# A change to a kernel

A Trainium2 kernel in Tile for eight cores. Each change is traced through the code before it is run; then its result is given, and at the end why.

## The inputs

From the reference program:

~~~python
kernel_name = 'mk_early_fusion_d1_tok_img768_r4_755968'
~~~

The reference program's inputs, by name, type and shape, before any split over the cores:

~~~text
x: bfloat16 [32, 64, 64, 3]
txt: bfloat16 [32, 32, 192]
L0_tok_W: bfloat16 [768, 192]
L0_tok_b: bfloat16 [192]
L0_tok_pos_emb: bfloat16 [16, 192]
L0_attn_Wq: bfloat16 [192, 192]
L0_attn_bq: bfloat16 [192]
L0_attn_Wk: bfloat16 [192, 192]
L0_attn_bk: bfloat16 [192]
L0_attn_Wv: bfloat16 [192, 192]
L0_attn_bv: bfloat16 [192]
L0_attn_Wo: bfloat16 [192, 192]
L0_attn_bo: bfloat16 [192]
L0_ffn_gate_w: bfloat16 [8, 192]
L0_ffn_w13: bfloat16 [8, 1024, 192]
L0_ffn_w2: bfloat16 [8, 192, 512]
L0_ffn_norm_w: bfloat16 [8, 192]
~~~

## The kernel

This version passes the check below.

~~~python
import numpy as np
import ml_dtypes
from concourse import mybir, bass
F32 = mybir.dt.float32
BF = mybir.dt.bfloat16
HF = mybir.dt.float16
U32 = mybir.dt.uint32
ALU = mybir.AluOpType
ACT = mybir.ActivationFunctionType
AX = mybir.AxisListType
CORES = ("core_a", "core_b", "hbm")
NEG = -1.0e30
def input_shard_spec():
    return {
        "x": (CORES, None, None, None),
        "txt": (CORES, None, None),
        "L0_ffn_w13": (CORES, None, None),
        "L0_ffn_w2": (CORES, None, None),
        "L0_ffn_norm_w": (CORES, None),
    }
def _consts():
    bf = ml_dtypes.bfloat16
    where = {}
    parts = []
    pos = [0]
    def add(name, arr, dt):
        n = arr.shape[1]
        a = np.zeros((128, n + (n % 2 if dt is not np.float32 else 0)), np.float32)
        a[: arr.shape[0], :n] = arr
        raw = np.ascontiguousarray(a.astype(dt)).view(np.float32)
        where[name] = (pos[0], raw.shape[1], n, dt)
        pos[0] += raw.shape[1]
        parts.append(raw)
    p = np.arange(96)
    inv = 1.0 / 10000.0 ** (np.arange(96, dtype=np.float32) * 2.0 / 192)
    ang = np.arange(48, dtype=np.float32)[:, None] * inv[None, :]
    cos, sin = np.cos(ang), np.sin(ang)
    cT = np.zeros((96, 2, 192), np.float32)
    sT = np.zeros((96, 2, 192), np.float32)
    for t in range(2):
        s = 2 * (p % 24) + t
        cT[:, t, 0::2] = cos[s]
        cT[:, t, 1::2] = cos[s]
        sT[:, t, 0::2] = -sin[s]
        sT[:, t, 1::2] = sin[s]
    add("identf", np.eye(96), np.float32)
    add("cos", cT.reshape(96, 384), np.float32)
    add("sin", sT.reshape(96, 384), np.float32)
    add("identh", np.eye(112), np.float16)
    idd = np.zeros((96, 112))
    idd[0:48, 0:48] = np.eye(48)
    idd[0:48, 64:112] = np.eye(48)
    add("identdup", idd, bf)
    q = np.arange(48)
    add("mask", np.where(q[None, :] > q[:, None], NEG, 0.0), bf)
    add("strict", (p[:, None] < p[None, :]).astype(np.float32), bf)
    add("incl", (p[:, None] <= p[None, :]).astype(np.float32), bf)
    add("ones", np.ones((96, 96)), bf)
    add("iota8", np.tile(np.arange(8.0), (96, 1)), np.float32)
    big = np.concatenate(parts, 1)
    sel = np.zeros((128, 2, 96))
    for b in range(4):
        for i in range(8):
            for t in range(2):
                sel[2 * i + t, t, b * 24 + i] = 1
                sel[16, t, b * 24 + i] = 1
    first = np.concatenate([np.eye(128), sel.reshape(128, 192)], 1).astype(bf)
    selt = np.zeros((8, 96, 8), np.float32)
    for pid in range(8):
        selt[pid, :, :pid] = 1.0
    return big, where, first, selt
def kernel(tc, ins, outs):
    nc = tc.nc
    out = outs[0]
    groups = [list(range(8))]
    big_np, where, first_np, selt_np = _consts()
    big_d = nc.inline_tensor(big_np, name="big_const")
    first_d = nc.inline_tensor(first_np, name="first_const")
    selt_d = nc.inline_tensor(selt_np, name="selt_const")
    V, A, G, T, S = nc.vector, nc.scalar, nc.gpsimd, nc.tensor, nc.sync
    with (
        tc.sbuf_pool(name="sb", bufs=1) as sb,
        tc.sbuf_pool(name="wk", bufs=3) as wk,
        tc.psum_pool(name="ph", bufs=1) as ph,
        tc.psum_pool(name="pb", bufs=5) as pb,
        tc.psum_pool(name="pw", bufs=2) as pw,
    ):
        def big(shape, dt=F32, name="big"):
            return pb.tile(shape, dt, tag="big", name=name)
        A.preload_act_table_set("natural_log_exp_and_others")
        xs = sb.tile([128, 384], BF, name="xs")
        S.dma_start(out=xs[:], in_=ins["x"][:].flatten().rearrange("(p f) -> p f", p=128))
        cf = sb.tile([128, 320], BF, name="cf")
        A.dma_start(out=cf[:], in_=first_d[:])
        tokw = sb.tile([96, 8, 192], BF, name="tokw")
        tokwd = ins["L0_tok_W"].rearrange("(j r) n -> r j n", r=96)
        S.dma_start(out=tokw[:, 0:4], in_=tokwd[:, 0:4])
        A.dma_start(out=tokw[:, 4:8], in_=tokwd[:, 4:8])
        wq = sb.tile([97, 2, 4, 192], BF, name="wq")
        for n, nm in enumerate(["q", "k", "v", "o"]):
            (S if n % 2 == 0 else A).dma_start(out=wq[0:96, :, n, :], in_=ins["L0_attn_W" + nm].rearrange("(c r) n -> r c n", r=96))
        cst = sb.tile([128, big_np.shape[1]], F32, name="cst")
        S.dma_start(out=cst[:], in_=big_d[:])
        w13n = sb.tile([128, 2, 4, 192], BF, name="w13n")
        A.dma_start(out=w13n[:], in_=ins["L0_ffn_w13"][0].rearrange("(f p c) d -> p f c d", f=2, c=4))
        w2n = sb.tile([96, 2, 512], BF, name="w2n")
        S.dma_start(out=w2n[:], in_=ins["L0_ffn_w2"][0].rearrange("(c r) h -> r c h", r=96))
        base = sb.tile([96, 2, 192], BF, name="base")
        V.memset(base[:], 0.0)
        posb = sb.tile([17, 192], BF, name="posb")
        G.dma_start(out=posb[0:16], in_=ins["L0_tok_pos_emb"][:])
        G.dma_start(out=posb[16:17], in_=ins["L0_tok_b"][:].unsqueeze(0))
        for b in range(4):
            G.dma_start(out=base[b * 24 + 8 : b * 24 + 24].rearrange("p t d -> p (t d)"),
                        in_=ins["txt"][b].rearrange("(i t) d -> i (t d)", t=2))
        for n, nm in enumerate(["q", "k", "v", "o"]):
            G.dma_start(out=wq[96:97, 1, n, :], in_=ins["L0_attn_b" + nm][:].unsqueeze(0))
        nw = sb.tile([96, 2], BF, name="nw")
        G.dma_start(out=nw[:], in_=ins["L0_ffn_norm_w"][0].rearrange("(c r) -> r c", r=96))
        gwn = sb.tile([8, 192], BF, name="gwn")
        G.dma_start(out=gwn[:], in_=ins["L0_ffn_gate_w"][:])
        selr = sb.tile([96, 8], F32, name="selr")
        pid = nc.gpsimd.partition_id()
        G.dma_start(out=selr[:], in_=selt_d[bass.ds(pid, 1)].squeeze(0))
        def C(name, p0, p1):
            o, w, n, dt = where[name]
            ap = cst[p0:p1, o : o + w]
            if dt is np.float16:
                ap = ap.bitcast(HF)
            elif dt is not np.float32:
                ap = ap.bitcast(BF)
            return ap[:, 0:n]
        ident = cf[:, 0:128]
        identh = C("identh", 0, 112)
        identf = C("identf", 0, 96)
        epsb = sb.tile([96, 1], F32, name="epsb")
        V.memset(epsb[:], 1e-5)
        xte = sb.tile([96, 8, 2, 4, 24], BF, name="xte")
        V.memset(xte[:], 0.0)
        hnT = sb.tile([97, 2, 192], HF, name="hnT")
        V.memset(hnT[96:97], 1.0)
        hnL = sb.tile([96, 2, 192], HF, name="hnL")
        oT = sb.tile([97, 2, 192], HF, name="oT")
        V.memset(oT[96:97], 1.0)
        qk = [sb.tile([96, 2, 12, 4, 16], HF, name=f"qk{t}") for t in range(2)]
        for t in range(2):
            V.memset(qk[t][:, :, :, 3, :], 0.0)
        v2 = sb.tile([128, 4, 6, 34], HF, name="v2")
        V.memset(v2[:], 0.0)
        V.memset(v2[0:48, :, :, 16], 1.0)
        V.memset(v2[64:112, :, :, 33], 1.0)
        Pm = [sb.tile([112, 12, 64], HF, name=f"Pm{p}") for p in range(2)]
        for p in range(2):
            V.memset(Pm[p][:, :, 48:64], 0.0)
        G.tensor_scalar(out=wq[0:96, :, 0, :], in0=wq[0:96, :, 0, :], scalar1=0.25, scalar2=None, op0=ALU.mult)
        G.tensor_scalar(out=wq[96:97, 1, 0, :], in0=wq[96:97, 1, 0, :], scalar1=0.25, scalar2=None, op0=ALU.mult)
        xv = sb.tile([128, 4, 2, 48], BF, name="xv")
        V.tensor_copy(out=xv[:], in_=xs[:].rearrange("p (a w f) -> p w a f", a=2, w=4))
        xT = big([96, 4, 128], BF, "xT")
        for w in range(4):
            T.transpose(xT[:, w, :], xv[:, w].rearrange("p a f -> p (a f)"), ident)
        for w in range(4):
            o = xte[:, :, w % 2, :, :].rearrange("p j b (h u) -> p j b h u", u=2)[:, :, :, 0:4, w // 2]
            i = xT[:, w, :].rearrange("p (b h j) -> p j b h", b=4, h=4)
            if w % 2 == 0:
                V.tensor_copy(out=o, in_=i)
            else:
                A.copy(out=o, in_=i)
        H = ph.tile([96, 2, 192], F32, name="H")
        ps = cf[0:17, 128:320].rearrange("p (t q) -> p t q", t=2)
        T.matmul(H[:], lhsT=ident[0:96, 0:96], rhs=base[:], start=True, stop=False, skip_group_check=True)
        for t in range(2):
            T.matmul(H[:, t, :], lhsT=ps[:, t, :], rhs=posb[:], start=False, stop=False, skip_group_check=True)
            for j in range(8):
                T.matmul(H[:, t, :], lhsT=xte[:, j, t].rearrange("p b i -> p (b i)"), rhs=tokw[:, j, :], start=False, stop=(j == 7), skip_group_check=True)
        def ln_stats(name):
            st = sb.tile([96, 2, 6], F32, name=name + "st")
            mv = sb.tile([96, 2, 2], F32, name=name + "mv")
            for t in range(2):
                V.bn_stats(out=st[:, t], in_=H[:, t])
            for t in range(2):
                V.bn_aggr(out=mv[:, t], in_=st[:, t])
            return mv
        mv1 = ln_stats("a")
        lnv1 = sb.tile([96, 2], F32, name="lnv1")
        rs1 = sb.tile([96, 2], F32, name="rs1")
        A.activation(out=lnv1[:], in_=mv1[:, :, 1], func=ACT.Ln, bias=epsb[:])
        A.activation(out=rs1[:], in_=lnv1[:], func=ACT.Exp, scale=-0.5)
        hn = sb.tile([96, 2, 192], F32, name="hn")
        hp = big([96, 2, 2, 96], F32, "hp")
        for t in range(2):
            V.tensor_scalar(out=hn[:, t], in0=H[:, t], scalar1=mv1[:, t, 0:1], scalar2=rs1[:, t : t + 1], op0=ALU.subtract, op1=ALU.mult)
            for c in range(2):
                T.transpose(hp[:, c, t, :], hn[:, t, c * 96 : c * 96 + 96], identf)
        for t in range(2):
            hi = hnT[0:96].rearrange("p c (q t) -> p c t q", t=2)[:, :, t]
            lo = hnL[:].rearrange("p c (q t) -> p c t q", t=2)[:, :, t]
            A.copy(out=hi, in_=hp[:, :, t])
            V.tensor_tensor(out=lo, in0=hp[:, :, t], in1=hi, op=ALU.subtract)
        qs = sb.tile([128, 6, 192], HF, name="qs")
        ks = sb.tile([128, 6, 192], HF, name="ks")
        for t in range(2):
            a = big([96, 2, 96, 2], F32, "a")
            af = a[:].rearrange("p n i u -> p (n i u)")
            for i, (src, c) in enumerate([(hnT, 0), (hnL, 0), (hnL, 1), (hnT, 1)]):
                kk = 97 if i == 3 else 96
                T.matmul(af, lhsT=src[0:kk, c].rearrange("p (q t) -> p t q", t=2)[:, t, :], rhs=wq[0:kk, c, 0:2, :], start=(i == 0), stop=(i == 3))
            t1 = wk.tile([96, 2, 96, 2], F32, name="t1")
            t2 = wk.tile([96, 2, 96, 2], F32, name="t2")
            cs = C("cos", 0, 96).rearrange("p (t i u) -> p t i u", t=2, u=2)[:, t]
            sn = C("sin", 0, 96).rearrange("p (t i u) -> p t i u", t=2, u=2)[:, t]
            V.tensor_tensor(out=t1[:].rearrange("p n i u -> p n (i u)"), in0=a[:].rearrange("p n i u -> p n (i u)"),
                            in1=cs.rearrange("p i u -> p (i u)").unsqueeze(1).to_broadcast([96, 2, 192]), op=ALU.mult)
            for u in range(2):
                V.tensor_tensor(out=t2[:, :, :, u], in0=a[:, :, :, 1 - u], in1=sn[:, :, u].unsqueeze(1).to_broadcast([96, 2, 96]), op=ALU.mult)
            r = wk.tile([96, 2, 12, 16], F32, name="r")
            V.tensor_tensor(out=r[:].rearrange("p n h d -> p (n h d)"), in0=t1[:].rearrange("p n i u -> p (n i u)"), in1=t2[:].rearrange("p n i u -> p (n i u)"), op=ALU.add)
            hl = qk[t]
            A.copy(out=hl[:, :, :, 0, :], in_=r[:])
            G.tensor_copy(out=hl[:, 0, :, 2, :], in_=hl[:, 0, :, 0, :])
            G.tensor_copy(out=hl[:, 1, :, 1, :], in_=hl[:, 1, :, 0, :])
            V.tensor_tensor(out=hl[:, 0, :, 1, :], in0=r[:, 0], in1=hl[:, 0, :, 0, :], op=ALU.subtract)
            V.tensor_tensor(out=hl[:, 1, :, 2, :], in0=r[:, 1], in1=hl[:, 1, :, 0, :], op=ALU.subtract)
            for n, dst in enumerate([qs, ks]):
                tp = big([128, 6, 96], HF, "tp")
                for g in range(6):
                    T.transpose(tp[:, g, :], hl[:, n, 2 * g : 2 * g + 2].rearrange("p h s d -> p (h s d)"), identh[0:96, 0:96])
                o = dst[:].rearrange("p g (q t) -> p g t q", t=2)[:, :, t]
                (V.tensor_copy if n == 0 else A.copy)(out=o, in_=tp[:])
        vp = big([112, 4, 96], F32, "vp")
        for b in range(4):
            for par in range(2):
                for c in range(2):
                    kk = 96 + c
                    T.matmul(vp[64 * par : 64 * par + 48, b, :], lhsT=hnT[0:kk, c, b * 48 : b * 48 + 48],
                             rhs=wq[0:kk, c, 2, :].rearrange("p (g u d) -> p u g d", u=2, d=16)[:, par], start=(c == 0), stop=(c == 1))
        for par in range(2):
            A.copy(out=v2[64 * par : 64 * par + 48, :, :, 17 * par : 17 * par + 16], in_=vp[64 * par : 64 * par + 48].rearrange("p b (g d) -> p b g d", d=16))
        identdup = C("identdup", 0, 96)
        maskb = C("mask", 0, 96).unsqueeze(1).to_broadcast([96, 6, 48])
        for p in range(2):
            sc = [big([112, 6, 48], F32, "s") for _ in range(2)]
            for par in range(2):
                T.matmul(sc[par][:], lhsT=identdup, rhs=maskb, start=True, stop=False, skip_group_check=True)
            for par in range(2):
                for bb in range(2):
                    b = 2 * p + bb
                    for g in range(6):
                        T.matmul(sc[par][64 * bb : 64 * bb + 48, g, :], lhsT=qs[64 * par : 64 * par + 64, g, b * 48 : b * 48 + 48],
                                 rhs=ks[64 * par : 64 * par + 64, g, b * 48 : b * 48 + 48], start=False, stop=True, skip_group_check=True)
                mn = wk.tile([112, 6], F32, name="mn")
                V.tensor_reduce(out=mn[:], in_=sc[par][:], axis=AX.X, op=ALU.max, negate=True)
                for g in range(6):
                    A.activation(out=Pm[p][:, 2 * g + par, 0:48], in_=sc[par][:, g, :], func=ACT.Exp, bias=mn[:, g : g + 1])
            pt = big([128, 6, 112], HF, "pt")
            for g in range(6):
                T.transpose(pt[:, g, :], Pm[p][:, 2 * g : 2 * g + 2, :].rearrange("p h k -> p (h k)"), identh)
            PT = wk.tile([128, 6, 112], HF, name="PT")
            V.tensor_copy(out=PT[:, 0:3], in_=pt[:, 0:3])
            A.copy(out=PT[:, 3:6], in_=pt[:, 3:6])
            o = big([112, 12, 17], F32, "o")
            for g in range(6):
                for bb in range(2):
                    mm = 64 if bb == 0 else 48
                    T.matmul(o[64 * bb : 64 * bb + mm, 2 * g : 2 * g + 2, :], lhsT=PT[:, g, 64 * bb : 64 * bb + mm], rhs=v2[:, 2 * p + bb, g, :], start=True, stop=True)
            rec = wk.tile([112, 12], F32, name="rec")
            V.reciprocal(out=rec[:], in_=o[:, :, 16])
            on = wk.tile([112, 12, 16], HF, name="on")
            V.tensor_tensor(out=on[:], in0=o[:, :, 0:16], in1=rec[:].unsqueeze(2).to_broadcast([112, 12, 16]), op=ALU.mult)
            po = big([96, 2, 112], HF, "po")
            for c in range(2):
                T.transpose(po[:, c, :], on[:, 6 * c : 6 * c + 6, :].rearrange("p h d -> p (h d)"), identh)
            for bb in range(2):
                b = 2 * p + bb
                (V.tensor_copy if bb == 0 else A.copy)(out=oT[0:96, :, b * 48 : b * 48 + 48], in_=po[:, :, 64 * bb : 64 * bb + 48])
        nwf = sb.tile([96, 2], F32, name="nwf")
        wm13 = sb.tile([96, 2, 1024], BF, name="wm13")
        wm2 = sb.tile([128, 768], BF, name="wm2")
        wall13 = sb.tile([96, 8, 2048], BF, name="wall13")
        wall2 = sb.tile([128, 8, 768], BF, name="wall2")
        with tc.high_priority():
            V.tensor_copy(out=nwf[:], in_=nw[:])
            for c in range(2):
                pA = pw.tile([96, 8, 128], BF, tag="w", name="pA")
                for f in range(8):
                    T.transpose(pA[:, f, :], w13n[:, f // 4, f % 4, c * 96 : c * 96 + 96], ident)
                A.activation(out=wm13[:, c], in_=pA[:].rearrange("p f n -> p (f n)"), func=ACT.Copy, scale=nwf[:, c : c + 1])
            pC = pw.tile([128, 4, 192], BF, tag="w", name="pC")
            for c in range(4):
                for d in range(2):
                    T.transpose(pC[:, c, d * 96 : d * 96 + 96], w2n[:, d, :].rearrange("p (h c) -> p h c", c=4)[:, :, c], ident[0:96, 0:96])
            A.copy(out=wm2[:], in_=pC[:].rearrange("p c n -> p (c n)"))
            with tc.collective(replica_groups=groups, shared_outs=[wall13[:], wall2[:]], sems=2) as cc:
                inc = cc.remote_dma_broadcast_einops(wall13[:], wm13[:].rearrange("p c n -> p (c n)"), remote_sem=cc.sems[0], repeat="R p c -> S p R c")
                inc2 = cc.remote_dma_broadcast_einops(wall2[:], wm2[:], remote_sem=cc.sems[1], repeat="R p c -> S p R c")
                cc.wait_inc(cc.sems[0], inc, acquire=[wall13[:]])
                cc.wait_inc(cc.sems[1], inc2, acquire=[wall2[:]])
        pG = pw.tile([96, 2, 8], BF, tag="w", name="pG")
        for c in range(2):
            T.transpose(pG[:, c, :], gwn[:, c * 96 : c * 96 + 96], ident[0:8, 0:8])
        gT = sb.tile([96, 2, 8], F32, name="gT")
        V.tensor_copy(out=gT[:], in_=pG[:])
        for t in range(2):
            for c in range(2):
                kk = 96 + c
                T.matmul(H[:, t, :], lhsT=oT[0:kk, c].rearrange("p (q t) -> p t q", t=2)[:, t, :], rhs=wq[0:kk, c, 3, :], start=False, stop=(c == 1), skip_group_check=True)
        mv2 = ln_stats("b")
        vv = sb.tile([96, 2, 2], F32, name="vv")
        V.tensor_scalar(out=vv[:, 0], in0=mv2[:, :, 1], scalar1=1.0 + 2.5e-7, scalar2=2.5e-12, op0=ALU.mult, op1=ALU.add)
        V.tensor_scalar(out=vv[:, 1], in0=mv2[:, :, 1], scalar1=1e-5, scalar2=None, op0=ALU.add)
        lv = sb.tile([96, 2, 2], F32, name="lv")
        A.activation(out=lv[:], in_=vv[:], func=ACT.Ln)
        zs = sb.tile([96, 2], F32, name="zs")
        A.activation(out=zs[:], in_=lv[:, 0], func=ACT.Exp, scale=-0.5)
        dl = sb.tile([96, 2], F32, name="dl")
        G.tensor_tensor(out=dl[:], in0=lv[:, 0], in1=lv[:, 1], op=ALU.subtract)
        ir = sb.tile([96, 2], F32, name="ir")
        A.activation(out=ir[:], in_=dl[:], func=ACT.Exp, scale=0.5)
        hir = sb.tile([96, 2], F32, name="hir")
        G.tensor_scalar(out=hir[:], in0=ir[:], scalar1=0.5, scalar2=None, op0=ALU.mult)
        z = sb.tile([96, 2, 192], F32, name="z")
        for t in range(2):
            V.tensor_scalar(out=z[:, t], in0=H[:, t], scalar1=mv2[:, t, 0:1], scalar2=zs[:, t : t + 1], op0=ALU.subtract, op1=ALU.mult)
        zp = big([96, 2, 2, 96], F32, "zp")
        for t in range(2):
            for c in range(2):
                T.transpose(zp[:, c, t, :], z[:, t, c * 96 : c * 96 + 96], identf)
        zb = sb.tile([96, 2, 192], BF, name="zb")
        V.tensor_copy(out=zb[:], in_=zp[:].rearrange("p k t q -> p k (t q)"))
        zf = sb.tile([96, 2, 192], F32, name="zf")
        V.tensor_copy(out=zf[:], in_=zp[:].rearrange("p k t q -> p k (t q)"))
        m8 = sb.tile([96, 2, 8], F32, name="m8")
        i8 = sb.tile([96, 2, 8], U32, name="i8")
        lg = big([96, 2, 8], F32, "lg")
        for t in range(2):
            for c in range(2):
                T.matmul(lg[:, t], lhsT=zf[:, c, t * 96 : t * 96 + 96], rhs=gT[:, c, :], start=(c == 0), stop=(c == 1))
        for t in range(2):
            V.max(out=m8[:, t], in_=lg[:, t])
            V.max_index(out=i8[:, t], in_max=m8[:, t], in_values=lg[:, t])
        ixf = sb.tile([96, 2, 2], F32, name="ixf")
        V.tensor_copy(out=ixf[:], in_=i8[:, :, 0:2])
        oh = sb.tile([96, 2, 2, 8], F32, name="oh")
        V.tensor_tensor(out=oh[:].rearrange("p t k e -> p (t k) e"),
                        in0=C("iota8", 0, 96).unsqueeze(1).to_broadcast([96, 4, 8]),
                        in1=ixf[:].rearrange("p t k -> p (t k)").unsqueeze(2).to_broadcast([96, 4, 8]), op=ALU.is_equal)
        mk = sb.tile([96, 2, 8], BF, name="mk")
        V.tensor_tensor(out=mk[:], in0=oh[:, :, 0], in1=oh[:, :, 1], op=ALU.add)
        pos = big([96, 3, 8], F32, "pos")
        strict, incl, ones = C("strict", 0, 96), C("incl", 0, 96), C("ones", 0, 96)
        T.matmul(pos[:, 2], lhsT=ones, rhs=mk[:, 0], start=True, stop=False)
        T.matmul(pos[:, 2], lhsT=ones, rhs=mk[:, 1], start=False, stop=True)
        for t in range(2):
            T.matmul(pos[:, t], lhsT=(strict if t == 0 else incl), rhs=mk[:, 0], start=True, stop=False)
            T.matmul(pos[:, t], lhsT=strict, rhs=mk[:, 1], start=False, stop=True)
        cnt = sb.tile([96, 8], F32, name="cnt")
        V.tensor_copy(out=cnt[:], in_=pos[:, 2])
        lpos = sb.tile([96, 2, 8], F32, name="lpos")
        V.tensor_copy(out=lpos[:], in_=pos[:, 0:2])
        call = sb.tile([96, 8, 8], F32, name="call")
        with tc.collective(replica_groups=groups, shared_outs=[call[:]], sems=1) as cc:
            inc = cc.remote_dma_broadcast_einops(call[:], cnt[:], remote_sem=cc.sems[0], repeat="R p c -> S p R c")
            cc.wait_inc(cc.sems[0], inc, acquire=[call[:]])
        df = sb.tile([96, 2], F32, name="df")
        V.tensor_tensor(out=df[:], in0=m8[:, :, 0], in1=m8[:, :, 1], op=ALU.subtract)
        V.tensor_tensor(out=df[:], in0=df[:], in1=hir[:], op=ALU.mult)
        th = sb.tile([96, 2], F32, name="th")
        A.activation(out=th[:], in_=df[:], func=ACT.Tanh)
        w12 = sb.tile([96, 2, 2], F32, name="w12")
        V.tensor_scalar(out=w12[:, :, 0], in0=th[:], scalar1=0.5, scalar2=0.5, op0=ALU.mult, op1=ALU.add)
        V.tensor_scalar(out=w12[:, :, 1], in0=th[:], scalar1=-0.5, scalar2=0.5, op0=ALU.mult, op1=ALU.add)
        tw = sb.tile([96, 2, 2, 8], F32, name="tw")
        V.tensor_tensor(out=tw[:].rearrange("p t k e -> p (t k) e"), in0=oh[:].rearrange("p t k e -> p (t k) e"),
                        in1=w12[:].rearrange("p t k -> p (t k)").unsqueeze(2).to_broadcast([96, 4, 8]), op=ALU.mult)
        cw0 = sb.tile([96, 2, 8], F32, name="cw0")
        V.tensor_tensor(out=cw0[:], in0=tw[:, :, 0], in1=tw[:, :, 1], op=ALU.add)
        bsel = sb.tile([96, 8, 8], F32, name="bsel")
        V.tensor_tensor(out=bsel[:], in0=call[:], in1=selr[:].unsqueeze(2).to_broadcast([96, 8, 8]), op=ALU.mult)
        bs = sb.tile([96, 8], F32, name="bs")
        V.tensor_reduce(out=bs[:], in_=bsel[:].rearrange("p r e -> p e r"), axis=AX.X, op=ALU.add)
        V.tensor_tensor(out=lpos[:], in0=lpos[:], in1=bs[:].unsqueeze(1).to_broadcast([96, 2, 8]), op=ALU.add)
        cw = sb.tile([96, 2, 8], F32, name="cw")
        V.scalar_tensor_tensor(out=cw[:], in0=lpos[:], scalar=480.0, in1=cw0[:], op0=ALU.is_lt, op1=ALU.mult)
        sw = sb.tile([96, 2], F32, name="sw")
        V.tensor_reduce(out=sw[:], in_=cw[:], axis=AX.X, op=ALU.add)
        V.tensor_tensor(out=sw[:], in0=sw[:], in1=ir[:], op=ALU.mult)
        acc = sb.tile([96, 2, 192], F32, name="acc")
        for t in range(2):
            V.scalar_tensor_tensor(out=acc[:, t], in0=z[:, t], scalar=sw[:, t : t + 1], in1=H[:, t], op0=ALU.mult, op1=ALU.add)
        mine = sb.tile([96, 2, 192], BF, name="mine")
        for e in range(8):
            y = pw.tile([96, 2, 192], F32, tag="w", name="y")
            a = wk.tile([128, 4, 192], BF, name="a")
            for hf in range(2):
                g = big([128, 2, 192], F32, "g")
                u = big([128, 2, 192], F32, "u")
                for ci in range(2):
                    for dst, f in ((g, 0), (u, 4)):
                        c = f + hf * 2 + ci
                        for k in range(2):
                            T.matmul(dst[:, ci], lhsT=wall13[:, e, k * 1024 + c * 128 : k * 1024 + c * 128 + 128], rhs=zb[:, k], start=(k == 0), stop=(k == 1))
                sg = wk.tile([128, 2, 192], BF, name="sg")
                A.activation(out=sg[:], in_=g[:], func=ACT.Silu)
                V.tensor_tensor(out=a[:, 2 * hf : 2 * hf + 2], in0=sg[:], in1=u[:], op=ALU.mult)
            for t in range(2):
                for c in range(4):
                    T.matmul(y[:, t], lhsT=a[:, c, t * 96 : t * 96 + 96], rhs=wall2[:, e, c * 192 : c * 192 + 192], start=(c == 0), stop=(c == 3))
            for t in range(2):
                V.scalar_tensor_tensor(out=(mine if e == 7 else acc)[:, t], in0=y[:, t], scalar=cw[:, t, e : e + 1], in1=acc[:, t], op0=ALU.mult, op1=ALU.add)
        every = sb.tile([96, 8, 384], BF, name="every")
        with tc.collective(replica_groups=groups, shared_outs=[every[:]], sems=1) as cc:
            inc = cc.remote_dma_broadcast_einops(every[:], mine[:].rearrange("p t d -> p (t d)"), remote_sem=cc.sems[0], repeat="R p c -> S p R c")
            cc.wait_inc(cc.sems[0], inc, acquire=[every[:]])
        S.dma_start(out=out[:].flatten().rearrange("(r p f) -> p r f", r=8, p=96), in_=every[:])
~~~

## The check

Each version is built for the chip and then run in the instruction-level simulator with its race detector on. The run must end, and the outputs must be finite and agree with the reference within bounds. A version can fail by a data race, a semaphore race, a deadlock, NaN or inf, wrong values, a read of memory that it has not written, or a refusal by the build. The simulator fills memory that was never written with NaN and refuses most reads of bytes that still belong to an earlier tile. Tile gives a tile its slot at its first write; tiles of one tag take their slots in the order in which the code first writes them, while other ready work may be reordered; a deadlock over slots is found when the kernel is built.

## Change 1, to the kernel above

~~~diff
--- before.py
+++ after.py
@@ -34,37 +34,28 @@
     p = np.arange(96)
     inv = 1.0 / 10000.0 ** (np.arange(96, dtype=np.float32) * 2.0 / 192)
     ang = np.arange(48, dtype=np.float32)[:, None] * inv[None, :]
-    cos, sin = np.cos(ang), np.sin(ang)
-    cT = np.zeros((96, 2, 192), np.float32)
-    sT = np.zeros((96, 2, 192), np.float32)
-    for t in range(2):
-        s = 2 * (p % 24) + t
-        cT[:, t, 0::2] = cos[s]
-        cT[:, t, 1::2] = cos[s]
-        sT[:, t, 0::2] = -sin[s]
-        sT[:, t, 1::2] = sin[s]
-    add("identf", np.eye(96), np.float32)
-    add("cos", cT.reshape(96, 384), np.float32)
-    add("sin", sT.reshape(96, 384), np.float32)
-    add("identh", np.eye(112), np.float16)
-    idd = np.zeros((96, 112))
-    idd[0:48, 0:48] = np.eye(48)
-    idd[0:48, 64:112] = np.eye(48)
+    s = 2 * (p % 24)[:, None] + np.arange(2)[None, :]
+    add("cos", np.cos(ang)[s].reshape(96, 192), np.float32)
+    add("sin", np.sin(ang)[s].reshape(96, 192), np.float32)
+    q = np.arange(48)
+    idd = np.zeros((48, 112))
+    idd[:, 0:48] = np.eye(48)
+    idd[:, 64:112] = np.eye(48)
     add("identdup", idd, bf)
-    q = np.arange(48)
     add("mask", np.where(q[None, :] > q[:, None], NEG, 0.0), bf)
+    add("maskT", np.where(q[:, None] > q[None, :], NEG, 0.0), bf)
+    blk = np.zeros((112, 112))
+    blk[0:48, 0:64] = 1
+    blk[64:112, 64:112] = 1
+    add("blk", blk, np.float16)
+    add("delta", idd.T, np.float16)
     add("strict", (p[:, None] < p[None, :]).astype(np.float32), bf)
     add("incl", (p[:, None] <= p[None, :]).astype(np.float32), bf)
-    add("ones", np.ones((96, 96)), bf)
     add("iota8", np.tile(np.arange(8.0), (96, 1)), np.float32)
     big = np.concatenate(parts, 1)
-    sel = np.zeros((128, 2, 96))
-    for b in range(4):
-        for i in range(8):
-            for t in range(2):
-                sel[2 * i + t, t, b * 24 + i] = 1
-                sel[16, t, b * 24 + i] = 1
-    first = np.concatenate([np.eye(128), sel.reshape(128, 192)], 1).astype(bf)
+    perm = np.zeros((128, 96))
+    perm[p, (p % 4) * 24 + p // 4] = 1
+    first = np.concatenate([np.eye(128), perm], 1).astype(bf)
     selt = np.zeros((8, 96, 8), np.float32)
     for pid in range(8):
         selt[pid, :, :pid] = 1.0
@@ -90,29 +81,28 @@
         A.preload_act_table_set("natural_log_exp_and_others")
         xs = sb.tile([128, 384], BF, name="xs")
         S.dma_start(out=xs[:], in_=ins["x"][:].flatten().rearrange("(p f) -> p f", p=128))
-        cf = sb.tile([128, 320], BF, name="cf")
-        A.dma_start(out=cf[:], in_=first_d[:])
-        tokw = sb.tile([96, 8, 192], BF, name="tokw")
+        first = sb.tile([128, 224], BF, name="first")
+        A.dma_start(out=first[:], in_=first_d[:])
+        ident, perm = first[:, 0:128], first[0:96, 128:224]
+        tokw = sb.tile([97, 8, 192], BF, name="tokw")
         tokwd = ins["L0_tok_W"].rearrange("(j r) n -> r j n", r=96)
-        S.dma_start(out=tokw[:, 0:4], in_=tokwd[:, 0:4])
-        A.dma_start(out=tokw[:, 4:8], in_=tokwd[:, 4:8])
+        S.dma_start(out=tokw[0:96, 0:4], in_=tokwd[:, 0:4])
+        A.dma_start(out=tokw[0:96, 4:8], in_=tokwd[:, 4:8])
+        base = sb.tile([96, 2, 192], BF, name="base")
+        S.dma_start(out=base[32:96].rearrange("p t d -> p (t d)"), in_=ins["txt"][:].rearrange("b (i t) d -> i b (t d)", t=2))
+        A.dma_start(out=base[0:32].rearrange("p t d -> p (t d)"),
+                    in_=ins["L0_tok_pos_emb"].rearrange("(i t) d -> i (t d)", t=2).unsqueeze(1).to_broadcast([8, 4, 384]))
         wq = sb.tile([97, 2, 4, 192], BF, name="wq")
         for n, nm in enumerate(["q", "k", "v", "o"]):
             (S if n % 2 == 0 else A).dma_start(out=wq[0:96, :, n, :], in_=ins["L0_attn_W" + nm].rearrange("(c r) n -> r c n", r=96))
         cst = sb.tile([128, big_np.shape[1]], F32, name="cst")
-        S.dma_start(out=cst[:], in_=big_d[:])
+        S.dma_start(out=cst[:, 0:384], in_=big_d[:, 0:384])
         w13n = sb.tile([128, 2, 4, 192], BF, name="w13n")
         A.dma_start(out=w13n[:], in_=ins["L0_ffn_w13"][0].rearrange("(f p c) d -> p f c d", f=2, c=4))
         w2n = sb.tile([96, 2, 512], BF, name="w2n")
         S.dma_start(out=w2n[:], in_=ins["L0_ffn_w2"][0].rearrange("(c r) h -> r c h", r=96))
-        base = sb.tile([96, 2, 192], BF, name="base")
-        V.memset(base[:], 0.0)
-        posb = sb.tile([17, 192], BF, name="posb")
-        G.dma_start(out=posb[0:16], in_=ins["L0_tok_pos_emb"][:])
-        G.dma_start(out=posb[16:17], in_=ins["L0_tok_b"][:].unsqueeze(0))
-        for b in range(4):
-            G.dma_start(out=base[b * 24 + 8 : b * 24 + 24].rearrange("p t d -> p (t d)"),
-                        in_=ins["txt"][b].rearrange("(i t) d -> i (t d)", t=2))
+        A.dma_start(out=cst[:, 384:], in_=big_d[:, 384:])
+        G.dma_start(out=tokw[96:97, 7], in_=ins["L0_tok_b"][:].unsqueeze(0))
         for n, nm in enumerate(["q", "k", "v", "o"]):
             G.dma_start(out=wq[96:97, 1, n, :], in_=ins["L0_attn_b" + nm][:].unsqueeze(0))
         nw = sb.tile([96, 2], BF, name="nw")
@@ -130,49 +120,49 @@
             elif dt is not np.float32:
                 ap = ap.bitcast(BF)
             return ap[:, 0:n]
-        ident = cf[:, 0:128]
-        identh = C("identh", 0, 112)
-        identf = C("identf", 0, 96)
+        xte = sb.tile([97, 8, 2, 4, 24], BF, name="xte")
+        V.memset(xte[:], 0.0)
+        V.memset(xte[96:97, :, :, :, 0:8], 1.0)
         epsb = sb.tile([96, 1], F32, name="epsb")
         V.memset(epsb[:], 1e-5)
-        xte = sb.tile([96, 8, 2, 4, 24], BF, name="xte")
-        V.memset(xte[:], 0.0)
         hnT = sb.tile([97, 2, 192], HF, name="hnT")
         V.memset(hnT[96:97], 1.0)
         hnL = sb.tile([96, 2, 192], HF, name="hnL")
-        oT = sb.tile([97, 2, 192], HF, name="oT")
+        oT = sb.tile([97, 2, 2, 96], HF, name="oT")
         V.memset(oT[96:97], 1.0)
         qk = [sb.tile([96, 2, 12, 4, 16], HF, name=f"qk{t}") for t in range(2)]
         for t in range(2):
             V.memset(qk[t][:, :, :, 3, :], 0.0)
-        v2 = sb.tile([128, 4, 6, 34], HF, name="v2")
-        V.memset(v2[:], 0.0)
+        v2 = sb.tile([112, 2, 12, 17], HF, name="v2")
         V.memset(v2[0:48, :, :, 16], 1.0)
-        V.memset(v2[64:112, :, :, 33], 1.0)
-        Pm = [sb.tile([112, 12, 64], HF, name=f"Pm{p}") for p in range(2)]
+        V.memset(v2[64:112, :, :, 16], 1.0)
+        PT = [sb.tile([112, 6, 2, 64], HF, name=f"PT{p}") for p in range(2)]
         for p in range(2):
-            V.memset(Pm[p][:, :, 48:64], 0.0)
-        G.tensor_scalar(out=wq[0:96, :, 0, :], in0=wq[0:96, :, 0, :], scalar1=0.25, scalar2=None, op0=ALU.mult)
-        G.tensor_scalar(out=wq[96:97, 1, 0, :], in0=wq[96:97, 1, 0, :], scalar1=0.25, scalar2=None, op0=ALU.mult)
+            V.memset(PT[p][:, :, :, 48:64], 1.0)
+        ones96 = sb.tile([96, 96], BF, name="ones96")
+        V.memset(ones96[:], 1.0)
         xv = sb.tile([128, 4, 2, 48], BF, name="xv")
         V.tensor_copy(out=xv[:], in_=xs[:].rearrange("p (a w f) -> p w a f", a=2, w=4))
         xT = big([96, 4, 128], BF, "xT")
         for w in range(4):
             T.transpose(xT[:, w, :], xv[:, w].rearrange("p a f -> p (a f)"), ident)
         for w in range(4):
-            o = xte[:, :, w % 2, :, :].rearrange("p j b (h u) -> p j b h u", u=2)[:, :, :, 0:4, w // 2]
+            o = xte[0:96, :, w % 2, :, 0:8].rearrange("p j b (h u) -> p j b h u", u=2)[:, :, :, :, w // 2]
             i = xT[:, w, :].rearrange("p (b h j) -> p j b h", b=4, h=4)
             if w % 2 == 0:
                 V.tensor_copy(out=o, in_=i)
             else:
                 A.copy(out=o, in_=i)
+        identf = sb.tile([96, 96], F32, name="identf")
+        V.tensor_copy(out=identf[:], in_=ident[0:96, 0:96])
+        identh = sb.tile([112, 112], HF, name="identh")
+        V.tensor_copy(out=identh[:], in_=ident[0:112, 0:112])
         H = ph.tile([96, 2, 192], F32, name="H")
-        ps = cf[0:17, 128:320].rearrange("p (t q) -> p t q", t=2)
-        T.matmul(H[:], lhsT=ident[0:96, 0:96], rhs=base[:], start=True, stop=False, skip_group_check=True)
-        for t in range(2):
-            T.matmul(H[:, t, :], lhsT=ps[:, t, :], rhs=posb[:], start=False, stop=False, skip_group_check=True)
+        T.matmul(H[:], lhsT=perm, rhs=base[:], start=True, stop=False, skip_group_check=True)
+        for t in range(2):
             for j in range(8):
-                T.matmul(H[:, t, :], lhsT=xte[:, j, t].rearrange("p b i -> p (b i)"), rhs=tokw[:, j, :], start=False, stop=(j == 7), skip_group_check=True)
+                kk = 97 if j == 7 else 96
+                T.matmul(H[:, t, :], lhsT=xte[0:kk, j, t].rearrange("p b i -> p (b i)"), rhs=tokw[0:kk, j, :], start=False, stop=(j == 7), skip_group_check=True)
         def ln_stats(name):
             st = sb.tile([96, 2, 6], F32, name=name + "st")
             mv = sb.tile([96, 2, 2], F32, name=name + "mv")
@@ -187,92 +177,103 @@
         A.activation(out=lnv1[:], in_=mv1[:, :, 1], func=ACT.Ln, bias=epsb[:])
         A.activation(out=rs1[:], in_=lnv1[:], func=ACT.Exp, scale=-0.5)
         hn = sb.tile([96, 2, 192], F32, name="hn")
-        hp = big([96, 2, 2, 96], F32, "hp")
-        for t in range(2):
+        for t in range(2):
+            hp = big([96, 2, 96], F32, "hp")
             V.tensor_scalar(out=hn[:, t], in0=H[:, t], scalar1=mv1[:, t, 0:1], scalar2=rs1[:, t : t + 1], op0=ALU.subtract, op1=ALU.mult)
             for c in range(2):
-                T.transpose(hp[:, c, t, :], hn[:, t, c * 96 : c * 96 + 96], identf)
-        for t in range(2):
+                T.transpose(hp[:, c, :], hn[:, t, c * 96 : c * 96 + 96], identf[:])
             hi = hnT[0:96].rearrange("p c (q t) -> p c t q", t=2)[:, :, t]
             lo = hnL[:].rearrange("p c (q t) -> p c t q", t=2)[:, :, t]
-            A.copy(out=hi, in_=hp[:, :, t])
-            V.tensor_tensor(out=lo, in0=hp[:, :, t], in1=hi, op=ALU.subtract)
+            A.copy(out=hi, in_=hp[:])
+            V.tensor_tensor(out=lo, in0=hp[:], in1=hi, op=ALU.subtract)
         qs = sb.tile([128, 6, 192], HF, name="qs")
         ks = sb.tile([128, 6, 192], HF, name="ks")
+        aa = []
         for t in range(2):
             a = big([96, 2, 96, 2], F32, "a")
-            af = a[:].rearrange("p n i u -> p (n i u)")
-            for i, (src, c) in enumerate([(hnT, 0), (hnL, 0), (hnL, 1), (hnT, 1)]):
-                kk = 97 if i == 3 else 96
-                T.matmul(af, lhsT=src[0:kk, c].rearrange("p (q t) -> p t q", t=2)[:, t, :], rhs=wq[0:kk, c, 0:2, :], start=(i == 0), stop=(i == 3))
+            aa.append(a)
+            for i, (src, c) in enumerate([(hnT, 0), (hnT, 1), (hnL, 0), (hnL, 1)]):
+                kk = 97 if i == 1 else 96
+                T.matmul(a[:].rearrange("p n i u -> p (n i u)"), lhsT=src[0:kk, c].rearrange("p (q t) -> p t q", t=2)[:, t, :], rhs=wq[0:kk, c, 0:2, :], start=(i == 0), stop=(i == 3))
+        vp = big([112, 2, 192], F32, "vp")
+        for p in range(2):
+            for bb in range(2):
+                b = 2 * p + bb
+                for c in range(2):
+                    kk = 96 + c
+                    T.matmul(vp[64 * bb : 64 * bb + 48, p, :], lhsT=hnT[0:kk, c, b * 48 : b * 48 + 48], rhs=wq[0:kk, c, 2, :], start=(c == 0), stop=(c == 1))
+        rr = []
+        for t in range(2):
+            a = aa[t]
             t1 = wk.tile([96, 2, 96, 2], F32, name="t1")
             t2 = wk.tile([96, 2, 96, 2], F32, name="t2")
-            cs = C("cos", 0, 96).rearrange("p (t i u) -> p t i u", t=2, u=2)[:, t]
-            sn = C("sin", 0, 96).rearrange("p (t i u) -> p t i u", t=2, u=2)[:, t]
-            V.tensor_tensor(out=t1[:].rearrange("p n i u -> p n (i u)"), in0=a[:].rearrange("p n i u -> p n (i u)"),
-                            in1=cs.rearrange("p i u -> p (i u)").unsqueeze(1).to_broadcast([96, 2, 192]), op=ALU.mult)
-            for u in range(2):
-                V.tensor_tensor(out=t2[:, :, :, u], in0=a[:, :, :, 1 - u], in1=sn[:, :, u].unsqueeze(1).to_broadcast([96, 2, 96]), op=ALU.mult)
-            r = wk.tile([96, 2, 12, 16], F32, name="r")
-            V.tensor_tensor(out=r[:].rearrange("p n h d -> p (n h d)"), in0=t1[:].rearrange("p n i u -> p (n i u)"), in1=t2[:].rearrange("p n i u -> p (n i u)"), op=ALU.add)
-            hl = qk[t]
-            A.copy(out=hl[:, :, :, 0, :], in_=r[:])
-            G.tensor_copy(out=hl[:, 0, :, 2, :], in_=hl[:, 0, :, 0, :])
-            G.tensor_copy(out=hl[:, 1, :, 1, :], in_=hl[:, 1, :, 0, :])
-            V.tensor_tensor(out=hl[:, 0, :, 1, :], in0=r[:, 0], in1=hl[:, 0, :, 0, :], op=ALU.subtract)
-            V.tensor_tensor(out=hl[:, 1, :, 2, :], in0=r[:, 1], in1=hl[:, 1, :, 0, :], op=ALU.subtract)
+            r = wk.tile([96, 2, 96, 2], F32, name="r")
+            rr.append(r)
+            cs, sn = (C(nm, 0, 96).rearrange("p (t i) -> p t i", t=2)[:, t].unsqueeze(1).unsqueeze(3).to_broadcast([96, 2, 96, 2]) for nm in ("cos", "sin"))
+            V.tensor_tensor(out=t1[:], in0=a[:], in1=cs, op=ALU.mult)
+            V.tensor_tensor(out=t2[:], in0=a[:], in1=sn, op=ALU.mult)
+            V.tensor_tensor(out=r[:, :, :, 0], in0=t1[:, :, :, 0], in1=t2[:, :, :, 1], op=ALU.subtract)
+            V.tensor_tensor(out=r[:, :, :, 1], in0=t1[:, :, :, 1], in1=t2[:, :, :, 0], op=ALU.add)
+            rv = r[:].rearrange("p n (h i) u -> p n h (i u)", h=12)
+            for n in range(2):
+                hw = qk[t][:, n, :, 0:3:2, :] if n == 0 else qk[t][:, n, :, 0:2, :]
+                A.copy(out=hw, in_=rv[:, n].unsqueeze(2).to_broadcast([96, 12, 2, 16]))
+        for t in range(2):
+            rv = rr[t][:].rearrange("p n (h i) u -> p n h (i u)", h=12)
             for n, dst in enumerate([qs, ks]):
+                hl = qk[t][:, n]
+                V.tensor_tensor(out=hl[:, :, 1 + n, :], in0=rv[:, n], in1=hl[:, :, 0, :], op=ALU.subtract)
                 tp = big([128, 6, 96], HF, "tp")
                 for g in range(6):
-                    T.transpose(tp[:, g, :], hl[:, n, 2 * g : 2 * g + 2].rearrange("p h s d -> p (h s d)"), identh[0:96, 0:96])
+                    T.transpose(tp[:, g, :], hl[:, 2 * g : 2 * g + 2].rearrange("p h s d -> p (h s d)"), identh[0:96, 0:96])
                 o = dst[:].rearrange("p g (q t) -> p g t q", t=2)[:, :, t]
                 (V.tensor_copy if n == 0 else A.copy)(out=o, in_=tp[:])
-        vp = big([112, 4, 96], F32, "vp")
-        for b in range(4):
+        for bb in range(2):
+            A.copy(out=v2[64 * bb : 64 * bb + 48, :, :, 0:16], in_=vp[64 * bb : 64 * bb + 48].rearrange("p b (h d) -> p b h d", d=16))
+        identdup, blk = C("identdup", 0, 48), C("blk", 0, 112)
+        delta = C("delta", 0, 112).unsqueeze(1).to_broadcast([112, 6, 48])
+        mask = [C(nm, 0, 48).unsqueeze(1).to_broadcast([48, 6, 48]) for nm in ("mask", "maskT")]
+        def scores(p, par, tr):
+            s = big([112, 6, 48], F32, "s")
+            T.matmul(s[:], lhsT=identdup, rhs=mask[tr], start=True, stop=False, skip_group_check=True)
+            l, r = (ks, qs) if tr else (qs, ks)
+            for bb in range(2):
+                b = 2 * p + bb
+                for g in range(6):
+                    T.matmul(s[64 * bb : 64 * bb + 48, g, :], lhsT=l[64 * par : 64 * par + 64, g, b * 48 : b * 48 + 48],
+                             rhs=r[64 * par : 64 * par + 64, g, b * 48 : b * 48 + 48], start=False, stop=True, skip_group_check=True)
+            return s
+        for p in range(2):
+            R = []
             for par in range(2):
-                for c in range(2):
-                    kk = 96 + c
-                    T.matmul(vp[64 * par : 64 * par + 48, b, :], lhsT=hnT[0:kk, c, b * 48 : b * 48 + 48],
-                             rhs=wq[0:kk, c, 2, :].rearrange("p (g u d) -> p u g d", u=2, d=16)[:, par], start=(c == 0), stop=(c == 1))
-        for par in range(2):
-            A.copy(out=v2[64 * par : 64 * par + 48, :, :, 17 * par : 17 * par + 16], in_=vp[64 * par : 64 * par + 48].rearrange("p b (g d) -> p b g d", d=16))
-        identdup = C("identdup", 0, 96)
-        maskb = C("mask", 0, 96).unsqueeze(1).to_broadcast([96, 6, 48])
+                s = scores(p, par, 0)
+                mn = wk.tile([112, 6], F32, name="mn")
+                V.tensor_reduce(out=mn[:], in_=s[:], axis=AX.X, op=ALU.max, negate=True)
+                R.append(wk.tile([112, 6, 48], HF, name="R"))
+                V.tensor_tensor(out=R[par][:], in0=delta, in1=mn[:].unsqueeze(2).to_broadcast([112, 6, 48]), op=ALU.mult)
+            for par in range(2):
+                s = scores(p, par, 1)
+                T.matmul(s[:], lhsT=blk, rhs=R[par][:], start=False, stop=True, skip_group_check=True)
+                A.activation(out=PT[p][:, :, par, 0:48], in_=s[:], func=ACT.Exp, scale=0.25)
         for p in range(2):
-            sc = [big([112, 6, 48], F32, "s") for _ in range(2)]
-            for par in range(2):
-                T.matmul(sc[par][:], lhsT=identdup, rhs=maskb, start=True, stop=False, skip_group_check=True)
-            for par in range(2):
-                for bb in range(2):
-                    b = 2 * p + bb
-                    for g in range(6):
-                        T.matmul(sc[par][64 * bb : 64 * bb + 48, g, :], lhsT=qs[64 * par : 64 * par + 64, g, b * 48 : b * 48 + 48],
-                                 rhs=ks[64 * par : 64 * par + 64, g, b * 48 : b * 48 + 48], start=False, stop=True, skip_group_check=True)
-                mn = wk.tile([112, 6], F32, name="mn")
-                V.tensor_reduce(out=mn[:], in_=sc[par][:], axis=AX.X, op=ALU.max, negate=True)
-                for g in range(6):
-                    A.activation(out=Pm[p][:, 2 * g + par, 0:48], in_=sc[par][:, g, :], func=ACT.Exp, bias=mn[:, g : g + 1])
-            pt = big([128, 6, 112], HF, "pt")
-            for g in range(6):
-                T.transpose(pt[:, g, :], Pm[p][:, 2 * g : 2 * g + 2, :].rearrange("p h k -> p (h k)"), identh)
-            PT = wk.tile([128, 6, 112], HF, name="PT")
-            V.tensor_copy(out=PT[:, 0:3], in_=pt[:, 0:3])
-            A.copy(out=PT[:, 3:6], in_=pt[:, 3:6])
             o = big([112, 12, 17], F32, "o")
-            for g in range(6):
+            for h in range(12):
                 for bb in range(2):
                     mm = 64 if bb == 0 else 48
-                    T.matmul(o[64 * bb : 64 * bb + mm, 2 * g : 2 * g + 2, :], lhsT=PT[:, g, 64 * bb : 64 * bb + mm], rhs=v2[:, 2 * p + bb, g, :], start=True, stop=True)
+                    T.matmul(o[64 * bb : 64 * bb + mm, h, :], lhsT=PT[p][64 * bb : 64 * bb + 48, h // 2, h % 2, 0:mm], rhs=v2[64 * bb : 64 * bb + 48, p, h, :], start=True, stop=True)
             rec = wk.tile([112, 12], F32, name="rec")
             V.reciprocal(out=rec[:], in_=o[:, :, 16])
             on = wk.tile([112, 12, 16], HF, name="on")
             V.tensor_tensor(out=on[:], in0=o[:, :, 0:16], in1=rec[:].unsqueeze(2).to_broadcast([112, 12, 16]), op=ALU.mult)
             po = big([96, 2, 112], HF, "po")
             for c in range(2):
-                T.transpose(po[:, c, :], on[:, 6 * c : 6 * c + 6, :].rearrange("p h d -> p (h d)"), identh)
+                T.transpose(po[:, c, :], on[:, 6 * c : 6 * c + 6, :].rearrange("p h d -> p (h d)"), identh[:])
             for bb in range(2):
                 b = 2 * p + bb
-                (V.tensor_copy if bb == 0 else A.copy)(out=oT[0:96, :, b * 48 : b * 48 + 48], in_=po[:, :, 64 * bb : 64 * bb + 48])
+                for t in range(2):
+                    (V.tensor_copy if t == 0 else A.copy)(
+                        out=oT[0:96, :, t, b * 24 : b * 24 + 24],
+                        in_=po[:, :, 64 * bb : 64 * bb + 48].rearrange("p c (i t) -> p c t i", t=2)[:, :, t])
         nwf = sb.tile([96, 2], F32, name="nwf")
         wm13 = sb.tile([96, 2, 1024], BF, name="wm13")
         wm2 = sb.tile([128, 768], BF, name="wm2")
@@ -303,7 +304,7 @@
         for t in range(2):
             for c in range(2):
                 kk = 96 + c
-                T.matmul(H[:, t, :], lhsT=oT[0:kk, c].rearrange("p (q t) -> p t q", t=2)[:, t, :], rhs=wq[0:kk, c, 3, :], start=False, stop=(c == 1), skip_group_check=True)
+                T.matmul(H[:, t, :], lhsT=oT[0:kk, c, t], rhs=wq[0:kk, c, 3, :], start=False, stop=(c == 1), skip_group_check=True)
         mv2 = ln_stats("b")
         vv = sb.tile([96, 2, 2], F32, name="vv")
         V.tensor_scalar(out=vv[:, 0], in0=mv2[:, :, 1], scalar1=1.0 + 2.5e-7, scalar2=2.5e-12, op0=ALU.mult, op1=ALU.add)
@@ -316,6 +317,7 @@
         G.tensor_tensor(out=dl[:], in0=lv[:, 0], in1=lv[:, 1], op=ALU.subtract)
         ir = sb.tile([96, 2], F32, name="ir")
         A.activation(out=ir[:], in_=dl[:], func=ACT.Exp, scale=0.5)
+        A.preload_act_table_set("silu_and_others")
         hir = sb.tile([96, 2], F32, name="hir")
         G.tensor_scalar(out=hir[:], in0=ir[:], scalar1=0.5, scalar2=None, op0=ALU.mult)
         z = sb.tile([96, 2, 192], F32, name="z")
@@ -347,7 +349,7 @@
         mk = sb.tile([96, 2, 8], BF, name="mk")
         V.tensor_tensor(out=mk[:], in0=oh[:, :, 0], in1=oh[:, :, 1], op=ALU.add)
         pos = big([96, 3, 8], F32, "pos")
-        strict, incl, ones = C("strict", 0, 96), C("incl", 0, 96), C("ones", 0, 96)
+        strict, incl, ones = C("strict", 0, 96), C("incl", 0, 96), ones96[:]
         T.matmul(pos[:, 2], lhsT=ones, rhs=mk[:, 0], start=True, stop=False)
         T.matmul(pos[:, 2], lhsT=ones, rhs=mk[:, 1], start=False, stop=True)
         for t in range(2):
~~~

### Trace

1. The diff in order.
 - `_consts`: `cos`/`sin` shrink to 96×192; `identf`, `identh`, `ones` leave; `identdup` becomes 48 rows; `maskT`, `blk`, `delta` arrive; `sel` becomes `perm`.
 - Loads: `cf` becomes `first` [128,224]; `tokw` gets row 96; `base` is filled by two DMAs in (i b) order; `cst` loads in two parts; `posb` goes.
 - Setup: `xte` row 96; `oT` [97,2,2,96]; `v2` [112,2,12,17]; `PT` replaces `Pm`; `ones96`; the 0.25 scaling of `wq` goes.
 - Token embedding: `perm` matmul, K=97 at j=7, identities made on chip.
 - LN, QKV and rotary: `hp` per t, `vp` [112,2,192], new rotary arithmetic, copies into `qk`.
 - Attention: `scores(p, par, tr)`, `R`, `PT`, `o` with K=48 matmuls.
 - Tail: `oT[0:kk, c, t]`, a `silu_and_others` preload, `ones96`.

2. Does the permuted base equal the old one? Rows 0:32 hold i*4+b from `to_broadcast([8, 4, 384])`; rows 32:96 hold 32+i*4+b from text. `perm[p, (p % 4) * 24 + p // 4] = 1` sends row 0 to 0, row 33 (b=1, i=8) to 32, row 95 to 95. All 96 rows are written before `rhs=base[:]`. The DMA sides are [64,384] and [16,4,384], with equal element counts in equal order; whether the builder demands equal shapes is not on the page. The values close.

3. The token bias: `xte[96:97, :, :, :, 0:8]` is 1 and `tokw[96:97, 7]` is `L0_tok_b`. Only j=7 reads 97 rows, so the bias is added once per t, for i<8 only. This matches the old selector row 16.

4. Are the moved constants written where they are read? `cos` and `sin` take 192 fp32 columns each, exactly `cst[:, 0:384]`; the rest is `cst[:, 384:]`. `identf` and `identh` are copied from `ident` before the transposes, and `ones96` is memset. Every name has a writer.

5. Rotary: `t2=a*sn`, then r0 = a0·cos − a1·sin and r1 = a1·cos + a0·sin, the old signs. For q, `0:3:2` fills slots 0 and 2 with the high half and `1 + n` = 1 takes the low half; for k, slots 0 and 1 are high and slot 2 low. Slot 3 stays zero. The layout is as before.

6. Does dropping the 0.25 change the softmax? `scale=0.25` multiplies score, mask and subtracted maximum together. `delta` puts mn[q] on the diagonal, and `blk` sums it over 48 rows, so each key row k receives mn[q] in column q. The fp16 rounding of `R` is common to numerator and denominator through column 16 of `v2`, so it cancels. `maskT` is NEG where k>q, as the transposed scores need. Rows 48:64 are zero from `identdup`, so `mn` there is 0 and nothing unwritten enters `R`. The arithmetic closes.

7. Unwritten reads in the PV product: lhsT and rhs take only rows 0:48 and 64:112, where `v2[..., 0:16]` comes from `vp` and column 16 is memset. `PT` columns 48:64 are 1.0, giving denominator 48 in output rows 48:64. `rec` is finite.

8. Slots: tag `big` has 5 banks. The order is xT, hp, hp, a, a, vp, tp×4, then scores. At the first `tp`, a0, a1 and vp may be live, but their readers need no later slot. In the score loop each `s` is released by its reduce or its exp; with tr=1, `R[par]` already exists. `R` has 3 slots with two needed per p. No cycle appears.

9. Which array rows do the score matmuls use? Take `scores(0, 1, 0)`. First `T.matmul(s[:], lhsT=identdup, rhs=mask[tr], start=True, ...)`: `identdup` is `C("identdup", 0, 48)`, so K=48 starting at partition 0, within rows 0–63. It writes partitions 0:112 of the bank, all four quadrants, 288 fp32 columns. Next, `l[64 * par : 64 * par + 64, ...]` with par=1 occupies rows 64–127 and writes `s[0:48, 0, :]`, quadrants 0 and 1 of the same bank, 48 columns. The row groups are disjoint and the bank × quadrant is shared.

10. Does program order close this? The Trainium skill's PSUM page says different row tiles cannot access the same bank at the same time and that software must synchronize them; it measured collisions for two row tiles of one tiling mode in one bank × quadrant. Here the mask is 64 rows by 128 columns and the score 64 by 64, so the measured case is not identical, but the stated restriction is about row tiles. Tile gives two TensorE instructions queue order only, and no semaphore stands between these two. In the old code the mask had K=96, which overlaps rows 64–127 and so both values of par; that overlap is gone. For par=0 both sit in rows 0–63. For par=1 the pair recurs at every p and tr: four times.

11. The other end of the group: `blk` has K=112, which overlaps both halves, so it opens no disjoint pair with the scores.

12. The `o` bank: bb=0 uses rows 0:48 and writes partitions 0:64; bb=1 uses rows 64:112 and writes 64:112. These are alternating row tiles of one mode in one bank, 24 matmuls per p. Quadrants differ, so the bank × quadrant measurement would spare them, while the quoted bank rule would not. The old `v2` with K=128 never alternated row tiles. This is a second, weaker exposure of the same kind.

13. `vp` uses K=96 or 97 for both bb, so no row tiles split. `oT` at column b*24+i is written by `c t i` copies and read by `oT[0:kk, c, t]`: b=0 covers 0–23, b=3 covers 72–95, complete.

14. `A.preload_act_table_set("silu_and_others")`: the Trainium skill does not name this set, so the printed lines do not settle whether Tanh and Silu share it. The passing code used Tanh and Silu without a preload; a wrong set costs a further load, while an unknown name would be a refusal.

15. Weighing: values, masks, coverage and slots close. Two uncertain builder points remain, the DMA shapes and the table name. The strongest fault is the K=48 mask matmul beside the par=1 score matmuls, two row tiles writing one bank and the same quadrants with only queue order between them; the `o` bank repeats the pattern across quadrants. The forecast is a PSUM bank conflict reported as a data race, moderated by the difference in tile column size.

Verdict before the run: it fails with a data race (chance of passing: 36 in 100).

### Result

The version passed the check.

## Why change 1 passed

A near version produced NaN or inf:

~~~text
concourse.bass_interp.WorkerFailure: Worker process crashed during simulation: 1 (exit code 1), 2 (exit code 1), 3 (exit code 1), 4 (exit code 1), 5 (exit code 1), 6 (exit code 1), 7 (exit code 1), 8 (exit code 1)
Worker 1 raised bass_rust.NonfiniteError: rec_462 has 3072 nonfinite elements, 14.285714285714285%
(The other workers' errors are in this exception's `raised`, and on stderr.)
~~~

From that version to this one:

~~~diff
--- before.py
+++ after.py
@@ -139,5 +139,5 @@
         PT = [sb.tile([112, 6, 2, 64], HF, name=f"PT{p}") for p in range(2)]
         for p in range(2):
-            V.memset(PT[p][:, :, :, 48:64], 0.0)
+            V.memset(PT[p][:, :, :, 48:64], 1.0)
         ones96 = sb.tile([96, 96], BF, name="ones96")
         V.memset(ones96[:], 1.0)
~~~

The riskiest place is the query padding. Scores are now built transposed, so `PT[p][:, :, par, 0:48]` carries queries on its free axis, and the bb=0 matmul takes `0:mm` with `mm` 64. Output rows 48:64 of `o` are therefore dot products of the padding with `v2`, whose column 16 is 1. `V.memset(PT[p][:, :, :, 48:64], 1.0)` makes each such denominator 48.

The near version differs only in writing 0.0 there. The denominator is then 0 and `V.reciprocal` gives inf. The message fits: 3072 is 14.2857% of 21504 = 112·12·16, the size of `rec` broadcast in the multiply, and 16 padding rows ·12·16 = 3072. The message names `rec`; that the reader is the multiply is likely.

Zero was harmless in the earlier kernel because `Pm[p][:, :, 48:64]` padded keys. Its padded query rows got exp of a zero score and zero bias, hence 1.

The rule, from the code: the denominator of a padded output row must be nonzero if its reciprocal is then read.

The trace in hindsight. Step 15 went wrong as a forecast; what steps 9 and 10 say of the code and of the pages is true. Step 10 itself says "the measured case is not identical", yet step 15 calls the mask and par=1 scores "the strongest fault". It was assumed that the check reports every pair of row tiles in one bank. The Trainium skill's TensorE page was not weighed: matmuls start and complete in program order, though those on different row groups overlap in time, so this order does not clear the pair. Between two TensorE writes, its PSUM page measured an error only for row tiles of one tiling mode in one bank and quadrant; here the mask tile is 128 columns wide and the score tile 64.

The printed code shows the pair is present, and the passing version still has it, as it has the alternating `o` tiles of step 12. On a chip both remain open: the general row-tile warning covers them, the pass does not clear them, not run. Step 7 had the real risk right: denominator 48, finite `rec`. The table name in step 14 was accepted by the build.

To carry over. When scores are transposed so that padding moves from keys to queries, recompute the denominator of every padded output row that a reciprocal reads; a zero fill that was safe for keys becomes a division by zero.
